# A change to a kernel

A Trainium2 kernel in raw Bass. Each change is traced through the code before it is run; then its result is given, and at the end why.

## The inputs

From the reference program:

~~~python
kernel_name = 'mk_seq_postln_d1_jaxref_r8_44db34'
~~~

The reference program's inputs, by name, type and shape:

~~~text
L0_attn_hidden_states: float32 [2, 1024, 512]
L0_attn_up_w: float32 [128, 512]
L0_attn_gate_w: float32 [128, 512]
L0_attn_local_point: float32 [128]
L0_attn_local_approx_output: float32 [512, 128]
L0_attn_fuse_weight: float32 [512, 128, 6]
L0_attn_discount_factor: float32 [6]
L0_attn_ffn_gate_w: float32 [1248, 512]
L0_attn_ffn_up_w: float32 [1248, 512]
L0_attn_ffn_down_w: float32 [512, 1248]
L0_ffn_c1_w: float32 [16, 512]
L0_ffn_c2_w: float32 [1792, 16]
L0_ffn_w1: float32 [1792, 512]
L0_ffn_w2t: float32 [1792, 512]
~~~

## The kernel

This version passes the check below. Parts that the changes do not touch are left out, as marked.

~~~python
from contextlib import ExitStack, contextmanager
import concourse.bass as bass
from concourse import mybir
F32 = mybir.dt.float32
F16 = mybir.dt.float16
BF16 = mybir.dt.bfloat16
I32 = mybir.dt.int32
U8 = mybir.dt.uint8
ALU = mybir.AluOpType
ACT = mybir.ActivationFunctionType
AX = mybir.AxisListType
ABSMAX = bass.bass_isa.ReduceOp.absmax
P = 128
TOKENS, H, S, G = 2048, 512, 128, 6
F1, F2, RANK, SPARSITY = 1248, 1792, 16, 32
THD, EPS = 2.5, 1e-5
KC = H // P
GT = 512
GROUPS = TOKENS // GT
TPG = GT // P
C1 = -(-F1 // P)
C2 = F2 // P
U1, U2 = C1 // 2, C2 // 2
BLOCKS = F2 // SPARSITY
COPIES = P // RANK
# ... lines 26 to 29 left out
W2_SLOT, W1_SLOT = 2 * H, 3 * H
W2_AT = 0
AUX_AT = W2_AT + C2 * W2_SLOT
# ... lines 33 to 49 stand in the diff
        self.engine, self.sem, self.base, self.n = engine, sem, 0, 0
    def did(self, instruction):
        instruction.then_inc(self.sem, 1)
        self.n += 1
    def settle(self):
        self.engine.wait_ge(self.sem, self.base + self.n)
# ... lines 56 to 63 left out
def program(nc, x, x_t, ug_t, point, discount, fuse_t, w1_all, c1_rep, c2_rep, w2_all, consts, out):
    ctx = ExitStack()
    with ctx:
        def sb(name, shape, dt):
            return ctx.enter_context(nc.sbuf_tensor(name, shape, dt))
        def sem(name):
            return ctx.enter_context(nc.semaphore(name))
        big = sb("big", [P, 2 * BIG_WORDS], F16)
        big16, big32 = big[:, :], big[:, :].bitcast(F32)
        rows = sb("rows", [P, GROUPS * TPG, H], F32)
        xs = sb("xs", [P, GROUPS * 2 * KC * GT], F16)
        work = sb("work", [P, 2 * 3072], F16)
        work32 = work[:, :].bitcast(F32)
        c2_stack = sb("c2_stack", [P, F2], BF16)
        c1_parts = sb("c1_parts", [P, 2 * KC * P], F16)
        const_sb = sb("const_sb", [P, CONST_COLS], F32)
        ident16 = sb("ident16", [P, P], F16)
        rev16 = sb("rev16", [P, SPARSITY], F16)
        winner = sb("winner", [P, GROUPS * TPG, BLOCKS], U8)
        point_sb = sb("point_sb", [P, 1], F32)
# ... lines 84 to 91 stand in the diff
        w_max, w_exp, w_scale, w_inv = sc[:, 28:30], sc[:, 30:32], sc[:, 32:34], sc[:, 34:36]
        gate_out, up_out, down_out = sc[:, 36:40], sc[:, 40:44], sc[:, 44:48]
        spare, hid_out = sc[:, 48:52], sc[:, 52:53]
        factor = sc[:, 53:53 + G]
        c1_part, c1_all, c1_exp, c1_scale, c1_inv = [sc[:, i:i + 1] for i in range(59, 64)]
# ... lines 97 to 109 stand in the diff
            at = 2 * W1_AT + k * 2 * H + part * H
            return lambda a, n: big16[:, bass.ds(s * (2 * W1_SLOT) + (at + a), n)]
        def w2_part(c, k, part):
            at = 2 * W2_AT + k * 2 * H + part * H
            return lambda a, n: big16[:, bass.ds(c * (2 * W2_SLOT) + (at + a), n)]
        def x_part16(g, part, kc, a=0, n=GT):
            return xs[:, bass.ds(g * (2 * KC * GT) + ((part * KC + kc) * GT + a), n)]
# ... lines 117 to 126 stand in the diff
        z_rest = words(a32 + H, P)
        z_hi = big16[:, a16 + 256:a16 + 384].bitcast(BF16)
        z_mid = big16[:, a16 + 384:a16 + 512].bitcast(BF16)
        z_stack = big16[:, a16 + 512:a16 + 640].bitcast(BF16)
# ... lines 131 to 133 left out
        lower16 = words(a32 + H + 1248, P // 2).bitcast(BF16)
# ... lines 135 to 139 left out
        pa, pb, pick_a, pick_b = bank("pa"), bank("pb"), bank("pick_a"), bank("pick_b")
        acc = [bank(f"acc{t}") for t in range(TPG)]
        pick_bank = [pick_a, pick_b]
        fuse_in = [sem(f"fuse_in{i}") for i in range(3)]
        vectors_in, small_in, c2_in = sem("vectors_in"), sem("small_in"), sem("c2_in")
        first_in = [sem(f"first_in{kc}") for kc in range(KC)]
        xt_in = [sem("xt_in0"), sem("xt_in1")]
        rows_in = [sem(f"rows_in{g}") for g in range(GROUPS)]
        w1_in = [sem("w1_in0"), sem("w1_in1")]
# ... lines 149 to 175 stand in the diff
        @block.sync
        def _(sp):
            for kc in range(KC):
                sp.dma_start(ug[:, kc * 2 * S:(kc + 1) * 2 * S], ug_t[:, kc * 2 * S:(kc + 1) * 2 * S]).then_inc(first_in[kc], 16)
                sp.dma_start(xt[0][:, kc * GT:(kc + 1) * GT], x_t[:, kc, 0:GT]).then_inc(first_in[kc], 16)
            def load_xt(g):
                sp.dma_start(xt[g % 2].rearrange("p (k t) -> p k t", k=KC),
                             x_t[:, :, g * GT:(g + 1) * GT]).then_inc(xt_in[g % 2], 16)
            def load_rows(g):
                sp.dma_start(rows[:, g * TPG:(g + 1) * TPG, :],
# ... lines 186 to 198 stand in the diff
                load_rows(1 + i)
                g = 2 + i
                sp.wait_ge(delta_pre_ready, g - 1)
                sp.wait_ge(xlo_ready, g - 1)
# ... lines 203 to 220 left out
        def _(pe):
# ... lines 222 to 228 left out
            def second_product(pair, j, weights, first, last, done=None, free=None):
                for t in range(TPG):
                    if free is not None:
                        pe.wait_ge(banks_added, free(t))
                    if t == 0 or free is not None:
                        apart(pe, tensor_passed)
                    for ap, wp in ((0, 0), (0, 1), (1, 0)):
                        mm = nc.tensor.matmul(acc[t][:, :], act_part(pair, j, ap, t * P, P), weights(wp)(0, H),
                                              start=(first and ap == wp), stop=(last and ap == 1))
# ... lines 238 to 268 stand in the diff
                for part in range(2):
                    for kc in range(KC):
                        mm = nc.tensor.transpose(dst[:, :].bitcast(F16)[:, part * H + kc * P:part * H + (kc + 1) * P],
                                                 x1_part[part][:, kc * P:(kc + 1) * P], ident16[:, :])
                mm.then_inc(x1t_ready, 1)
# ... lines 274 to 304 left out
            def down(g, u, kind, tile=None):
                before = g * U1 + u - 1
                for j in range(2):
# ... lines 308 to 311 left out
                    second_product(before, j, lambda part: w1_part(slot, 2, part), first, last,
                                   done=down_ready if last else None,
                                   free=(lambda t: added(1, g - 1, t)) if first else None)
                    if tile is not None:
                        if j == 0:
# ... lines 317 to 346 stand in the diff
                    c = (u - 1) * 2 + j if kind != "last" else C2 - 2 + j
                    pe.wait_ge(act_lo, N1 + before * 2 + j + 1)
                    first, last = kind == "first" and j == 0, kind == "last" and j == 1
# ... lines 350 to 404 left out
                    unit2(g, 3 * i + 2, z2(tile), none, s(tile, 0), "middle")
                    unit2(g, 3 * i + 3, s(tile, 1), none, s(tile, 2), "middle")
                    if i == 0:
                        unit2(g, 4, s(tile, 3), none, none, "middle")
# ... lines 409 to 419 left out
            for t in range(TPG):
                for j in range(2):
                    for ap, wp in ((0, 0), (0, 1), (1, 0)):
                        mm = nc.tensor.matmul(acc[t][:, :], act_part(before + GROUPS * U1, j, ap, t * P, P),
                                              w2_part(C2 - 2 + j, 1, wp)(0, H), start=False, stop=(j == 1 and ap == 1))
                mm.then_inc(sparse_ready, 1)
# ... lines 426 to 441 stand in the diff
                               scale=x_scale[:, bass.ds(g, 1)]).then_inc(xhi_ready, 1)
            def w1_high(d0, d1):
                for d in range(d0, d1):
                    s = C1 - 1 - d
                    for k in range(3):
                        if d:
# ... lines 448 to 464 stand in the diff
                    n = g * C1 + u * 2 + j
                    act.wait_ge(gate_ready, n + 1)
                    if not start:
                        act.wait_ge(act_lo, n - 1)
                    apart(act, act_passed)
                    act.activation(act32[j], pa[:, :], ACT.Silu, scale=gate_out[:, bass.ds(g, 1)]).then_inc(silu_ready, 1)
# ... lines 471 to 474 left out
                    act.activation(act_part(pair, j, 0), act32[j], ACT.Copy).then_inc(act_hi, 1)
                    if weights is not None and j == 0:
                        w2_high(weights, weights + 1)
                    if tile is not None:
                        if j == 0:
                            x1_high(tile)
# ... lines 481 to 487 stand in the diff
                act.activation(x1_part[0], rows[:, bass.ds(tile, 1), :].rearrange("p a m -> p (a m)"), ACT.Copy,
                               scale=X1_SCALE).then_inc(x1_hi, 1)
            def x1t_copy(g, t, src):
# ... lines 491 to 493 left out
                act.activation(dst[:, :, bass.ds(t * P, P)], src[:, :].bitcast(F16).rearrange("p (k t) -> p k t", k=2 * KC),
                               ACT.Copy).then_inc(x1t_copied, 1)
            def w2_high(c0, c1):
                act.wait_ge(w_scaled, 2)
                with act.Fori(c0, c1) as c:
                    for k in range(2):
                        act.wait_ge(w2_lo, c * 2 + (k + 1))
# ... lines 501 to 511 stand in the diff
                    swiglu(g, u, tile=g * TPG + u - (TPG + 1))
                swiglu(g + 1, 0)
            with act.Fori(1, U1) as u:
# ... lines 515 to 533 left out
            with act.Fori(2, GROUPS) as g:
                with act.Fori(0, U2) as u:
                    hidden(g, u)
        @block.gpsimd
# ... lines 538 to 555 stand in the diff
        @block.vector
        def _(dve):
            v = nc.vector
            steps = Steps(dve, vstep)
            step, settle = steps.did, steps.settle
            dve.sem_inc(banks_added, TPG)
            dve.sem_inc(score_used, PICKS)
            dve.sem_inc(w2_lo, 2)
            def power_scales(m, e, s, inv, signal):
                m, e, s, inv = (a.bitcast(I32) for a in (m, e, s, inv))
                step(v.tensor_scalar(e, m, 0x7F800000, None, ALU.bitwise_and))
                settle()
                step(v.tensor_scalar(e, e, float((127 - 40) << 23), float((127 + 40) << 23), ALU.max, ALU.min))
                settle()
                step(v.tensor_scalar(inv, e, float(-(TOP << 23)), None, ALU.add))
                v.tensor_scalar(s, e, -1.0, float((254 + TOP) << 23), ALU.mult, ALU.add).then_inc(signal, 1)
            def take_tile(tile, t, scalar):
                r = rows[:, bass.ds(tile, 1), :].rearrange("p a m -> p (a m)")
                v.scalar_tensor_tensor(out=r, in0=acc[t][:, :], scalar=scalar, in1=r,
                                       op0=ALU.mult, op1=ALU.add).then_inc(banks_added, 1)
# ... lines 576 to 597 stand in the diff
                v.tensor_reduce(w_part[:, col:col + 1], src[:, i * half:(i + 1) * half], axis=AX.X, op=ALU.max,
                                apply_absolute_value=True).then_inc(max_part, 1)
            def w1_low(d0, d1):
                for d in range(d0, d1):
                    s = C1 - 1 - d
                    for k in range(3):
                        dve.wait_ge(w1_hi, 3 * d + k + 1)
                        v.scalar_tensor_tensor(out=w1_part(s, k, 1)(0, H), in0=w1_raw[:, s * W1_SLOT + k * H:s * W1_SLOT + (k + 1) * H],
                                               scalar=w_scale[:, 0:1], in1=w1_part(s, k, 0)(0, H),
                                               op0=ALU.mult, op1=ALU.subtract).then_inc(w1_lo, 1)
            def scale_phase1():
                dve.wait_ge(max_ready, MAX_ORDER.index(("w", 1)) + 1)
                step(v.tensor_tensor(w_max[:, 0:1], w_all[:, 0:1], w_all[:, 1:2], ALU.max))
                settle()
                power_scales(w_max[:, 0:1], w_exp[:, 0:1], w_scale[:, 0:1], w_inv[:, 0:1], w_scaled)
            def scale_phase1_sums():
                dve.wait_ge(w_scaled, 1)
                dve.wait_ge(x_scaled, GROUPS)
                settle()
                step(v.tensor_scalar(gate_out, x_inv, w_inv[:, 0:1], None, ALU.mult))
                step(v.tensor_scalar(up_out, x_scale, w_scale[:, 0:1], 2.0 ** -59, ALU.mult, ALU.mult))
                settle()
                step(v.scalar_tensor_tensor(out=spare, in0=gate_out, scalar=2.0 ** 59, in1=gate_out, op0=ALU.mult, op1=ALU.mult))
# ... lines 621 to 682 stand in the diff
                dve.wait_ge(silu_ready, n + 1)
                v.scalar_tensor_tensor(out=act32[j], in0=pb[:, :], scalar=up_out[:, bass.ds(g, 1)], in1=act32[j],
                                       op0=ALU.mult, op1=ALU.mult).then_inc(swiglu_ready, 1)
# ... lines 686 to 722 left out
            def x1_low(tile):
                dve.wait_ge(x1_hi, tile + 1)
                v.scalar_tensor_tensor(out=x1_part[1], in0=rows[:, bass.ds(tile, 1), :].rearrange("p a m -> p (a m)"),
                                       scalar=X1_SCALE, in1=x1_part[0], op0=ALU.mult, op1=ALU.subtract).then_inc(x1_lo, 1)
            def stack_z(tile, src):
                dve.wait_ge(z_ready, tile + 1)
# ... lines 729 to 747 stand in the diff
                s = src[:, 0:PICK_COLS].rearrange("p (b j) -> p b j", j=SPARSITY)
                h = hit[b].rearrange("p (b j) -> p b j", j=SPARSITY)
# ... lines 750 to 759 left out
            def w2_low(c0, c1):
                dve.wait_ge(w_scaled, 2)
                with dve.Fori(c0, c1) as c:
                    for k in range(2):
                        dve.wait_ge(w2_hi, c * 2 + (k + 1))
# ... lines 765 to 792 stand in the diff
                swiglu(g, u, 0)
                pick(tile, 1, pick_b)
                if nxt is not None:
                    x1_low(nxt)
                pick(tile, 2, pick_a)
                swiglu(g, u, 1)
                pick(tile, 3, pick_b)
            TILE_STEPS = Z_STEPS + PICKS * PICK_STEPS
            def group1(g):
                moments(g - 1, 1)
                swiglu(g, 1, 0)
                normalise(g - 1, x1_ready)
                swiglu(g, 1, 1)
                x1_low(g * TPG - TPG)
                with steps.loop(2, U1, TILE_STEPS) as u:
                    unit1(g, u, (g - 1) * TPG + (u - 2), (g - 1) * TPG + (u - 1))
# ... lines 809 to 871 left out
def constants():
    import numpy as np
# ... lines 874 to 883 stand in the diff
           L0_ffn_c1_w, L0_ffn_c2_w, L0_ffn_w1, L0_ffn_w2t):
    import numpy as np
# ... lines 886 to 889 left out
    X = a(L0_attn_hidden_states).reshape(TOKENS, H)
# ... lines 891 to 897 left out
    down = padded(a(L0_attn_ffn_down_w), 1).T.reshape(C1, P, H).transpose(1, 0, 2)
    w1 = chunks_first(a(L0_ffn_w1)).reshape(P, C2, H)
    w2 = a(L0_ffn_w2t).reshape(C2, P, H).transpose(1, 0, 2)
    fuse = np.concatenate([a(L0_attn_local_approx_output)[:, :, None], a(L0_attn_fuse_weight)], axis=2)
# ... lines 902 to 911 left out
        "c2_rep": np.tile(a(L0_ffn_c2_w).T, (COPIES, 1)),
# ... lines 913 to 922 left out
~~~

## The check

Each version is built for the chip and then run in the instruction-level simulator with its race detector on. The run must end, and the outputs must be finite and agree with the reference within bounds. A version can fail by a data race, a semaphore race, a deadlock, NaN or inf, wrong values, a read of memory that it has not written, or a refusal by the build. The simulator fills memory that was never written with NaN and refuses most reads of bytes that still belong to an earlier tile.

## Change 1, to the kernel above

~~~diff
--- before.py
+++ after.py
@@ -33,17 +33,19 @@
 AUX_WORDS = 2048
 W1_AT = AUX_AT + AUX_WORDS
 BIG_WORDS = W1_AT + C1 * W1_SLOT
+TERMS = G + 1
+RING = 3
 XT_AT = W2_AT
 FUSE_AT = XT_AT + 2 * KC * GT
-UG_AT = FUSE_AT + (G + 1) * H
+UG_AT = FUSE_AT + (TERMS + 1) * H
 TERM_AT = UG_AT + KC * 2 * S
-DELTA_AT = TERM_AT + (G + 1) * GT
-assert DELTA_AT + 3 * GT <= AUX_AT
+assert TERM_AT + TERMS * GT <= W1_AT - W1_SLOT
 TOP = 13
 X1_SCALE = 2.0 ** 9
 HID_SCALE = 2.0 ** -17
-CONST_COLS = 6 + SPARSITY + P
-MAX_ORDER = [("x", 0), ("c1", 0), ("x", 1), ("w", 0), ("x", 2), ("w", 1), ("x", 3), ("w", 2)]
+CONST_COLS = 4 + SPARSITY + P
+MAX_ORDER = [("x", 0), ("t", 0), ("c1", 0), ("x", 1), ("t", 1), ("w", 0), ("x", 2), ("t", 2), ("w", 1), ("x", 3), ("t", 3),
+             ("w", 2)]
 LOWER = 2.0 ** 34
 class Steps:
     def __init__(self, engine, sem):
@@ -84,8 +86,9 @@
         disc_sb = sb("disc_sb", [P, G], F32)
         sc = sb("sc", [P, 64], F32)
         small = sb("small", [P, 44], F32)
-        slice_mask = [const_sb[:, i:i + 1] for i in range(6)]
-        ident32 = const_sb[:, 6 + SPARSITY:6 + SPARSITY + P]
+        z_later, z_last, c2_later, c2_last = [const_sb[:, i:i + 1] for i in range(4)]
+        rev32 = const_sb[:, 4:4 + SPARSITY]
+        ident32 = const_sb[:, 4 + SPARSITY:4 + SPARSITY + P]
         x_part, x_all = sc[:, 0:4], sc[:, 4:8]
         w_part, w_all = sc[:, 8:12], sc[:, 12:16]
         x_exp, x_scale, x_inv = sc[:, 16:20], sc[:, 20:24], sc[:, 24:28]
@@ -97,13 +100,24 @@
         stats = small[:, 0:24].rearrange("p (t s) -> p t s", t=TPG)
         mv = small[:, 24:32].rearrange("p (t s) -> p t s", t=TPG)
         ve, y, ya = small[:, 32:36], small[:, 36:40], small[:, 40:44]
+        t_part, t_all = small[:, 0:4], small[:, 4:8]
+        t_exp, t_scale, t_inv, t_in = small[:, 8:12], small[:, 12:16], small[:, 16:20], small[:, 20:24]
+        f_part, f_max, f_exp, f_scale, f_inv = small[:, 24:27], small[:, 27:28], small[:, 28:29], small[:, 29:30], small[:, 30:31]
+        fuse_scale = small[:, 31:31 + TERMS]
+        u_max, d_max, d_two, k_two, factor_max = [small[:, i:i + 1] for i in range(38, 43)]
         def words(at, n):
             return big32[:, at:at + n]
         xt = [words(XT_AT + i * KC * GT, KC * GT) for i in range(2)]
-        fuse = [words(FUSE_AT + m * H, H) for m in range(G + 1)]
+        fuse_raw = [words(FUSE_AT + (m + 1) * H, H) for m in range(TERMS)]
         ug = words(UG_AT, KC * 2 * S)
-        term = [words(TERM_AT + m * GT, GT) for m in range(G + 1)]
-        delta, keep, delta_keep = [words(DELTA_AT + i * GT, GT) for i in range(3)]
+        def fuse_part(m, part):
+            at = 2 * (FUSE_AT + m * H) + part * H
+            return big16[:, at:at + H]
+        def term_part(m, part, a=0, n=GT):
+            at = 2 * (TERM_AT + m * GT) + part * GT + a
+            return big16[:, at:at + n]
+        term = [work32[:, i * GT:(i + 1) * GT] for i in range(RING)]
+        delta, keep, delta_keep = [work32[:, (RING + i) * GT:(RING + i + 1) * GT] for i in range(3)]
         w1_raw = words(W1_AT - W1_SLOT, C1 * W1_SLOT)
         w2_raw = words(W2_AT + W2_SLOT, C2 * W2_SLOT)
         def w1_part(s, k, part):
@@ -117,10 +131,11 @@
         act32 = [work32[:, j * GT:(j + 1) * GT] for j in range(2)]
         def act_part(pair, j, part, a=0, n=GT):
             return work[:, bass.ds((pair % 2) * (4 * GT) + (4 * GT + (2 * j + part) * GT + a), n)]
-        c2_raw = work32[:, 0:F2]
-        c2_round = work[:, 2 * F2:3 * F2].bitcast(BF16)
-        assert 3 * F2 <= 6144
-        c1_raw = xs[:, (GROUPS - 1) * 2 * KC * GT:(GROUPS - 1) * 2 * KC * GT + 2 * KC * P].bitcast(F32)
+        def spare_x(g, a, n):
+            return xs[:, g * 2 * KC * GT + a:g * 2 * KC * GT + a + n]
+        c2_raw = spare_x(GROUPS - 2, 0, 2 * F2).bitcast(F32)
+        c1_raw = spare_x(GROUPS - 1, 0, 2 * KC * P).bitcast(F32)
+        c2_round = spare_x(GROUPS - 1, 2 * KC * P, F2).bitcast(BF16)
         a32 = AUX_AT
         x1_part = [big16[:, 2 * a32 + i * H:2 * a32 + (i + 1) * H] for i in range(2)]
         a16 = 2 * (a32 + H)
@@ -149,27 +164,37 @@
         w2_in = [sem("w2_in0"), sem("w2_in1")]
         out_done = sem("out_done")
         u_ready, delta_pre_ready, taylor_ready = sem("u_ready"), sem("delta_pre_ready"), sem("taylor_ready")
+        term_used = sem("term_used")
         gate_ready, up_ready, down_ready = sem("gate_ready"), sem("up_ready"), sem("down_ready")
         x1t_ready, z_ready, score_ready = sem("x1t_ready"), sem("z_ready"), sem("score_ready")
         hid_ready, sparse_ready = sem("hid_ready"), sem("sparse_ready")
-        factor_ready, fuse_scaled, u_copied, xhi_ready = sem("factor_ready"), sem("fuse_scaled"), sem("u_copied"), sem("xhi_ready")
+        factor_ready, fuse_hi, u_copied, xhi_ready = sem("factor_ready"), sem("fuse_hi"), sem("u_copied"), sem("xhi_ready")
+        term_hi, c2_cast = sem("term_hi"), sem("c2_cast")
         silu_ready, act_hi = sem("silu_ready"), sem("act_hi")
         w1_hi, w2_hi = sem("w1_hi"), sem("w2_hi")
         x1_hi, x1t_copied, c1_hi = sem("x1_hi"), sem("x1t_copied"), sem("c1_hi")
-        act_lo, max_ready = sem("act_lo"), sem("max_ready")
+        act_lo, max_ready, term_lo = sem("act_lo"), sem("max_ready"), sem("term_lo")
         vstep = sem("vstep")
         delta_ready, terms_ready, banks_added = sem("delta_ready"), sem("terms_ready"), sem("banks_added")
+        u_measured, term_scaled, fuse_scaled, fuse_lo, c2_rest = [
+            sem(n) for n in ("u_measured", "term_scaled", "fuse_scaled", "fuse_lo", "c2_rest")]
         max_part, x_scaled, w_scaled, xlo_ready = sem("max_part"), sem("x_scaled"), sem("w_scaled"), sem("xlo_ready")
         w1_lo, w2_lo, swiglu_ready = sem("w1_lo"), sem("w2_lo"), sem("swiglu_ready")
         x1_ready, x1_lo, z_stacked, score_used = sem("x1_ready"), sem("x1_lo"), sem("z_stacked"), sem("score_used")
         c1_scaled, c1_lo = sem("c1_scaled"), sem("c1_lo")
+        f_scaled, t_scaled = sem("f_scaled"), sem("t_scaled")
         c2_stacked, mask_ready, rows_out = sem("c2_stacked"), sem("mask_ready"), sem("rows_out")
-        W2_UNIT, W2_FIRST = 5, 2
-        W1_EARLY = 3
+        W2_UNIT, W2_FIRST = 6, 2
+        W1_EARLY, W1_UNIT = 4, 2
         N1 = GROUPS * C1
         def added(phase, g, t):
             return TPG * (1 + GROUPS * phase) + TPG * g + (t + 1)
         act_passed, vector_passed, tensor_passed = sem("act_passed"), sem("vector_passed"), sem("tensor_passed")
+        FUSE_LOADS = ((0, 2), (2, 4), (4, TERMS))
+        def u_bank(g):
+            return (pa, pick_a)[g % 2]
+        def delta_bank(g):
+            return (pb, pick_b)[g % 2]
         def apart(engine, passed):
             engine.sem_inc(passed, 1)
         block = ctx.enter_context(nc.Block())
@@ -186,13 +211,13 @@
                              x[g * GT:(g + 1) * GT, :].rearrange("(t p) m -> p t m", p=P)).then_inc(rows_in[g], 16)
             for dst, src in ((point_sb[:, :], point), (disc_sb[:, :], discount)):
                 sp.dma_start(dst, src).then_inc(vectors_in, 16)
-            for i, (m0, m1) in enumerate(((0, 1), (1, 4), (4, G + 1))):
-                sp.dma_start(words(FUSE_AT + m0 * H, (m1 - m0) * H), fuse_t[:, m0 * H:m1 * H]).then_inc(fuse_in[i], 16)
+            for i, (m0, m1) in enumerate(FUSE_LOADS):
+                sp.dma_start(words(FUSE_AT + (m0 + 1) * H, (m1 - m0) * H), fuse_t[:, m0 * H:m1 * H]).then_inc(fuse_in[i], 16)
+            load_xt(1)
             for dst, src in ((const_sb[:, :], consts), (c1_raw, c1_rep)):
                 sp.dma_start(dst, src).then_inc(small_in, 16)
-            load_xt(1)
+            sp.dma_start(c2_raw, c2_rep).then_inc(c2_in, 16)
             load_rows(0)
-            sp.dma_start(c2_raw, c2_rep).then_inc(c2_in, 16)
             half = C1 // 2 * W1_SLOT
             for i in range(2):
                 sp.dma_start(w1_raw[:, i * half:(i + 1) * half], w1_all[:, i * half:(i + 1) * half]).then_inc(w1_in[i], 16)
@@ -238,31 +263,39 @@
                     if done is not None:
                         mm.then_inc(done, 1)
             ug_v = ug.rearrange("p (k s) -> p k s", k=KC)
-            def phase0(g, i):
-                for dst, col, done in ((pa, 0, u_ready), (pb, S, delta_pre_ready)):
+            def up_and_delta(g):
+                if g:
+                    pe.wait_ge(xt_in[g % 2], (g + 1) // 2 * 16)
+                if g >= 2:
+                    pe.wait_ge(u_copied, g - 1)
+                    pe.wait_ge(delta_ready, g - 1)
+                for dst, col, done in ((u_bank(g), 0, u_ready), (delta_bank(g), S, delta_pre_ready)):
                     for kc in range(KC):
                         if g == 0 and col == 0:
                             pe.wait_ge(first_in[kc], 32)
-                        mm = nc.tensor.matmul(dst[:, :], ug_v[:, kc, col:col + S], xt[i][:, kc * GT:(kc + 1) * GT],
+                        mm = nc.tensor.matmul(dst[:, :], ug_v[:, kc, col:col + S], xt[g % 2][:, kc * GT:(kc + 1) * GT],
                                               start=(kc == 0), stop=(kc == KC - 1))
                     mm.then_inc(done, 1)
-                for m in range(G + 1):
-                    if m == 0:
-                        pe.wait_ge(u_copied, g + 1)
-                        pe.wait_ge(fuse_in[0], 16)
-                        pe.wait_ge(banks_added, g * TPG + TPG)
-                    else:
-                        pe.wait_ge(terms_ready, g * G + m)
-                        pe.wait_ge(fuse_scaled, m)
+            def taylor(g):
+                for m in range(TERMS):
+                    pe.wait_ge(term_lo, g * TERMS + m + 1)
+                    if g == 0:
+                        pe.wait_ge(fuse_lo, m + 1)
                     for t in range(TPG):
-                        mm = nc.tensor.matmul(acc[t][:, :], term[m][:, t * P:(t + 1) * P], fuse[m],
-                                              start=(m == 0), stop=(m == G))
+                        if m == 0:
+                            pe.wait_ge(banks_added, g * TPG + t + 1)
+                        for tp, fp in ((0, 0), (0, 1), (1, 0)):
+                            mm = nc.tensor.matmul(acc[t][:, :], term_part(m, tp, t * P, P), fuse_part(m, fp),
+                                                  start=(m == 0 and tp == fp), stop=(m == G and tp == 1))
                         if m == G:
                             mm.then_inc(taylor_ready, 1)
+                    if m < G:
+                        mm.then_inc(term_used, 1)
+            up_and_delta(0)
             for g in range(GROUPS):
-                if g:
-                    pe.wait_ge(xt_in[g % 2], (g + 1) // 2 * 16)
-                phase0(g, g % 2)
+                if g + 1 < GROUPS:
+                    up_and_delta(g + 1)
+                taylor(g)
             def transposes(tile, dst, free):
                 pe.wait_ge(x1_lo, tile + 1)
                 pe.wait_ge(score_used, free)
@@ -317,30 +350,34 @@
                             transposes(tile, pick_a, tile * PICKS + 3)
                         else:
                             z_product(tile, g - 1, u - 1, pick_b, tile * PICKS + 4)
-            pe.wait_ge(xlo_ready, GROUPS)
-            pe.wait_ge(c1_lo, 1)
-            pe.wait_ge(c2_stacked, 1)
-            pe.wait_ge(banks_added, added(0, GROUPS - 1, TPG - 1))
-            pe.wait_ge(w1_lo, 3 * 2)
-            pe.wait_ge(u_copied, GROUPS)
-            pe.wait_ge(delta_ready, GROUPS)
-            unit1(0, 0, start=True)
-            pe.wait_ge(w1_lo, 3 * C1)
-            def group1(g, picks):
-                t = (lambda u: (g - 1) * TPG + (u - 1)) if picks else (lambda u: None)
+            def group1(g):
+                def t(u):
+                    return (g - 1) * TPG + (u - 1)
                 unit1(g, 1)
                 down(g, 1, "first", t(1))
                 with pe.Fori(2, U1) as u:
                     unit1(g, u, t(u - 1))
                     down(g, u, "middle", t(u))
-            group1(0, False)
+            pe.wait_ge(xlo_ready, 1)
+            pe.wait_ge(u_copied, GROUPS)
+            pe.wait_ge(delta_ready, GROUPS)
+            for u in range(U1):
+                pe.wait_ge(w1_lo, 3 * 2 * (u + 1))
+                unit1(0, u, start=(u == 0))
+                if u == 1:
+                    pe.wait_ge(banks_added, added(0, GROUPS - 1, TPG - 1))
+                if u:
+                    down(0, u, "first" if u == 1 else "middle")
+            pe.wait_ge(c1_lo, 1)
+            pe.wait_ge(c2_stacked, 1)
+            pe.wait_ge(xlo_ready, GROUPS)
             unit1(1, 0)
             down(1, 0, "last")
             with pe.Fori(1, GROUPS - 1) as g:
-                group1(g, True)
+                group1(g)
                 unit1(g + 1, 0, g * TPG - 1)
                 down(g + 1, 0, "last")
-            group1(GROUPS - 1, True)
+            group1(GROUPS - 1)
             def second2(g, u, kind, after_first):
                 before = g * U2 + u - 1
                 for j in range(2):
@@ -426,16 +463,30 @@
         @block.scalar
         def _(act):
             act.wait_ge(vectors_in, 16 * 2)
-            def copy_u(g):
+            act.activation(factor, disc_sb[:, :], ACT.Exp, scale=-1.0).then_inc(factor_ready, 1)
+            def fuse_high(m):
+                if m:
+                    act.wait_ge(fuse_lo, m)
+                act.activation(fuse_part(m, 0), fuse_raw[m], ACT.Copy, scale=fuse_scale[:, m:m + 1]).then_inc(fuse_hi, 1)
+            def terms_high(g):
                 act.wait_ge(u_ready, g + 1)
-                act.activation(term[0], pa[:, :], ACT.Copy).then_inc(u_copied, 1)
-            act.activation(factor, disc_sb[:, :], ACT.Exp, scale=-1.0).then_inc(factor_ready, 1)
-            act.wait_ge(factor_ready, 1)
-            for m in range(1, G + 1):
-                act.wait_ge(fuse_in[1 + (m > 3)], 16)
-                if m == 3:
-                    copy_u(0)
-                act.activation(fuse[m], fuse[m], ACT.Copy, scale=factor[:, m - 1:m]).then_inc(fuse_scaled, 1)
+                act.wait_ge(term_scaled, g + 1)
+                if g:
+                    act.wait_ge(term_lo, g * TERMS + 1 - RING)
+                act.activation(term[g * TERMS % RING], u_bank(g)[:, :], ACT.Copy, scale=t_in[:, g:g + 1]).then_inc(u_copied, 1)
+                for m in range(TERMS):
+                    n = g * TERMS + m
+                    if m:
+                        act.wait_ge(terms_ready, g * G + m)
+                    else:
+                        act.wait_ge(u_copied, g + 1)
+                    if g and m < G:
+                        act.wait_ge(term_used, (g - 1) * G + m + 1)
+                    elif g:
+                        act.wait_ge(taylor_ready, g * TPG)
+                    act.activation(term_part(m, 0), term[n % RING], ACT.Copy).then_inc(term_hi, 1)
+                    if g == 0:
+                        fuse_high(m)
             def x_hi(g, i):
                 act.wait_ge(x_scaled, g + 1)
                 act.activation(xs[:, bass.ds(g * (2 * KC * GT), KC * GT)], xt[i], ACT.Copy,
@@ -448,17 +499,21 @@
                             act.wait_ge(w1_lo, 3 * (d - 1) + k + 1)
                         act.activation(w1_part(s, k, 0)(0, H), w1_raw[:, s * W1_SLOT + k * H:s * W1_SLOT + (k + 1) * H],
                                        ACT.Copy, scale=w_scale[:, 0:1]).then_inc(w1_hi, 1)
+            act.wait_ge(fuse_scaled, 1)
             for g in range(GROUPS):
-                if g:
-                    copy_u(g)
-                x_hi(g, g % 2)
+                terms_high(g)
                 if g == 0:
                     act.wait_ge(c1_scaled, 1)
                     act.activation(c1_parts[:, 0:KC * P], c1_raw, ACT.Copy, scale=c1_scale).then_inc(c1_hi, 1)
-                if g == 2:
-                    act.wait_ge(w_scaled, 1)
-                    w1_high(0, W1_EARLY)
-            w1_high(W1_EARLY, C1)
+                    act.wait_ge(c2_in, 16)
+                    act.activation(c2_round, c2_raw, ACT.Copy).then_inc(c2_cast, 1)
+                    act.wait_ge(c2_rest, 1)
+                    act.activation(c2_round, c2_raw, ACT.Copy).then_inc(c2_cast, 1)
+                if g >= 2:
+                    act.wait_ge(c2_stacked, 1)
+                x_hi(g, g % 2)
+            act.wait_ge(w_scaled, 1)
+            w1_high(0, W1_EARLY)
             def swiglu(g, u, start=False, tile=None, weights=None):
                 pair = g * U1 + u
                 for j in range(2):
@@ -481,7 +536,7 @@
                         else:
                             x1t_copy(g - 1, u - 1, pick_a)
                 if weights is not None:
-                    w2_high(weights + W2_FIRST, min(weights + W2_UNIT, C2))
+                    w2_high(weights + W2_FIRST, W2_UNIT if weights == 0 else C2)
             def x1_high(tile):
                 act.wait_ge(x1_ready, tile + 1)
                 apart(act, act_passed)
@@ -501,11 +556,11 @@
                         apart(act, act_passed)
                         act.activation(w2_part(c, k, 0)(0, H), big32[:, bass.ds(c * W2_SLOT + (W2_AT + W2_SLOT + k * H), H)],
                                        ACT.Copy, scale=w_scale[:, 1:2]).then_inc(w2_hi, 1)
-            swiglu(0, 0, start=True)
-            with act.Fori(1, 3) as u:
-                swiglu(0, u)
-            for i in range(3):
-                swiglu((3 + i) // U1, (3 + i) % U1, weights=i * W2_UNIT)
+            for u in range(U1):
+                swiglu(0, u, start=(u == 0), weights=0 if u == U1 - 1 else None)
+                if u < 3:
+                    w1_high(W1_EARLY + u * W1_UNIT, W1_EARLY + (u + 1) * W1_UNIT)
+            swiglu(1, 0, weights=W2_UNIT)
             act.wait_ge(w2_lo, 2 * C2 + 2)
             with act.Fori(1, GROUPS - 1) as g:
                 with act.Fori(1, U1) as u:
@@ -538,18 +593,25 @@
         def _(pool):
             def reduce_max(i):
                 what, col = MAX_ORDER[i]
-                part, whole = {"x": (x_part, x_all), "w": (w_part, w_all), "c1": (c1_part, c1_all)}[what]
+                part, whole = {"x": (x_part, x_all), "t": (t_part, t_all), "w": (w_part, w_all), "c1": (c1_part, c1_all)}[what]
                 pool.wait_ge(max_part, i + 1)
                 nc.gpsimd.partition_all_reduce(whole[:, col:col + 1], part[:, col:col + 1], P, ABSMAX).then_inc(max_ready, 1)
             def low(pair, j, n):
                 pool.wait_ge(act_hi, n + 1)
                 nc.gpsimd.tensor_tensor(act_part(pair, j, 1), act32[j], act_part(pair, j, 0), ALU.subtract).then_inc(act_lo, 1)
-            for i in range(7):
+            def terms_low(g):
+                for m in range(TERMS):
+                    n = g * TERMS + m
+                    pool.wait_ge(term_hi, n + 1)
+                    nc.gpsimd.tensor_tensor(term_part(m, 1), term[n % RING], term_part(m, 0), ALU.subtract).then_inc(term_lo, 1)
+            for i in range(len(MAX_ORDER) - 1):
                 reduce_max(i)
+                if MAX_ORDER[i][0] == "t":
+                    terms_low(MAX_ORDER[i][1])
             with pool.Fori(0, 3) as u:
                 for j in range(2):
                     low(u, j, u * 2 + j)
-            reduce_max(7)
+            reduce_max(len(MAX_ORDER) - 1)
             with pool.Fori(3, GROUPS * (U1 + U2)) as u:
                 for j in range(2):
                     low(u, j, u * 2 + j)
@@ -576,22 +638,14 @@
             def small_constants():
                 dve.wait_ge(small_in, 16 * 2)
                 step(v.tensor_copy(ident16[:, :], ident32))
-                step(v.tensor_copy(rev16[:, :], const_sb[:, 6:6 + SPARSITY]))
+                step(v.tensor_copy(rev16[:, :], rev32))
             def stack_c2():
-                dve.wait_ge(c2_in, 16)
-                for i in range(3):
-                    step(v.tensor_copy(c2_round, c2_raw))
-                    settle()
-                    if i == 0:
-                        step(v.tensor_scalar(c2_stack[:, :], c2_round, slice_mask[3], None, ALU.mult))
-                    else:
-                        ins = v.scalar_tensor_tensor(out=c2_stack[:, :], in0=c2_round, scalar=slice_mask[3 + i],
-                                                     in1=c2_stack[:, :], op0=ALU.mult, op1=ALU.add)
-                        step(ins) if i == 1 else ins.then_inc(c2_stacked, 1)
-                    if i < 2:
-                        step(v.tensor_tensor(c2_raw, c2_raw, c2_round, ALU.subtract))
-                        settle()
-                dve.wait_ge(c2_stacked, 1)
+                dve.wait_ge(c2_cast, 1)
+                v.scalar_tensor_tensor(out=c2_raw, in0=c2_round, scalar=c2_later, in1=c2_raw,
+                                       op0=ALU.mult, op1=ALU.add).then_inc(c2_rest, 1)
+                dve.wait_ge(c2_cast, 2)
+                v.scalar_tensor_tensor(out=c2_stack[:, :], in0=c2_round, scalar=c2_last, in1=c2_raw,
+                                       op0=ALU.mult, op1=ALU.add).then_inc(c2_stacked, 1)
             def weights_max(i, src, halves, col):
                 dve.wait_ge(halves[i], 16)
                 half = src.shape[1] // 2
@@ -621,62 +675,128 @@
                 settle()
                 step(v.tensor_scalar(down_out, spare, w_inv[:, 0:1], None, ALU.mult))
                 settle()
-            for g in range(GROUPS):
-                i = g % 2
+            def fuse_max(i):
+                m0, m1 = FUSE_LOADS[i]
+                dve.wait_ge(fuse_in[i], 16)
+                step(v.tensor_reduce(f_part[:, i:i + 1], words(FUSE_AT + (m0 + 1) * H, (m1 - m0) * H), axis=AX.X, op=ALU.max,
+                                     apply_absolute_value=True))
+            def scale_fuse():
+                dve.wait_ge(factor_ready, 1)
+                step(v.tensor_reduce(factor_max, factor, axis=AX.X, op=ALU.max))
+                step(v.tensor_reduce(f_max, f_part, axis=AX.X, op=ALU.max))
+                settle()
+                step(v.scalar_tensor_tensor(out=f_max, in0=factor_max, scalar=1.0, in1=f_max, op0=ALU.max, op1=ALU.mult))
+                settle()
+                power_scales(f_max, f_exp, f_scale, f_inv, f_scaled)
+                dve.wait_ge(f_scaled, 1)
+                step(v.tensor_copy(fuse_scale[:, 0:1], f_scale))
+                v.tensor_scalar(fuse_scale[:, 1:TERMS], factor, f_scale, None, ALU.mult).then_inc(fuse_scaled, 1)
+            def x_max(g):
                 if g == 0:
                     for kc in range(KC):
                         dve.wait_ge(first_in[kc], 32)
                 else:
-                    dve.wait_ge(xt_in[i], 16 * ((g + 1) // 2))
-                v.tensor_reduce(x_part[:, g:g + 1], xt[i], axis=AX.X, op=ALU.max,
+                    dve.wait_ge(xt_in[g % 2], 16 * ((g + 1) // 2))
+                v.tensor_reduce(x_part[:, g:g + 1], xt[g % 2], axis=AX.X, op=ALU.max,
                                 apply_absolute_value=True).then_inc(max_part, 1)
+            def measure(g):
+                dve.wait_ge(u_ready, g + 1)
+                step(v.tensor_reduce(u_max, u_bank(g)[:, :], axis=AX.X, op=ALU.max, apply_absolute_value=True))
                 dve.wait_ge(vectors_in, 16 * 2)
                 dve.wait_ge(delta_pre_ready, g + 1)
-                v.tensor_scalar(delta, pb[:, :], point_sb[:, 0:1], None, ALU.subtract).then_inc(delta_ready, 1)
+                v.tensor_scalar(delta, delta_bank(g)[:, :], point_sb[:, 0:1], None, ALU.subtract).then_inc(delta_ready, 1)
                 dve.wait_ge(delta_ready, g + 1)
-                dve.wait_ge(u_copied, g + 1)
-                v.tensor_tensor(term[1], term[0], delta, ALU.mult).then_inc(terms_ready, 1)
+                step(v.tensor_reduce(d_max, delta, axis=AX.X, op=ALU.max, apply_absolute_value=True))
+            def bound_terms(g):
+                settle()
+                step(v.tensor_scalar(k_two, d_max, THD, 1.0, ALU.min, ALU.max))
+                step(v.tensor_tensor(d_two, d_max, d_max, ALU.mult))
+                settle()
+                step(v.tensor_tensor(k_two, k_two, k_two, ALU.mult))
+                step(v.tensor_tensor(d_two, d_two, d_two, ALU.mult))
+                settle()
+                step(v.scalar_tensor_tensor(out=d_two, in0=d_two, scalar=1.0, in1=k_two, op0=ALU.max, op1=ALU.mult))
+                settle()
+                step(v.scalar_tensor_tensor(out=d_two, in0=d_two, scalar=f_inv, in1=u_max, op0=ALU.mult, op1=ALU.mult))
+                settle()
+                v.tensor_copy(t_part[:, g:g + 1], d_two).then_inc(max_part, 1)
+            def scale_terms(g):
+                dve.wait_ge(max_ready, MAX_ORDER.index(("t", g)) + 1)
+                power_scales(t_all[:, g:g + 1], t_exp[:, g:g + 1], t_scale[:, g:g + 1], t_inv[:, g:g + 1], t_scaled)
+                dve.wait_ge(t_scaled, g + 1)
+                v.tensor_tensor(t_in[:, g:g + 1], t_scale[:, g:g + 1], f_inv, ALU.mult).then_inc(term_scaled, 1)
+            def keep_delta():
                 step(v.scalar_tensor_tensor(out=keep, in0=delta, scalar=-THD, in1=delta, op0=ALU.is_ge, op1=ALU.mult))
                 settle()
                 step(v.scalar_tensor_tensor(out=delta_keep, in0=delta, scalar=THD, in1=keep, op0=ALU.is_le, op1=ALU.mult))
-                for m in range(2, G + 1):
-                    dve.wait_ge(terms_ready, g * G + m - 1)
+            def make_terms(g):
+                for m in range(1, TERMS):
+                    n = g * TERMS + m
+                    if m == 1:
+                        dve.wait_ge(u_copied, g + 1)
+                    else:
+                        dve.wait_ge(terms_ready, g * G + m - 1)
+                    if n >= RING:
+                        dve.wait_ge(term_lo, n + 1 - RING)
                     if m == 5:
                         settle()
-                    v.tensor_tensor(term[m], term[m - 1], delta_keep if m == 5 else delta, ALU.mult).then_inc(terms_ready, 1)
-                    if m == 3:
-                        dve.wait_ge(max_ready, MAX_ORDER.index(("x", g)) + 1)
-                        power_scales(x_all[:, g:g + 1], x_exp[:, g:g + 1], x_scale[:, g:g + 1], x_inv[:, g:g + 1], x_scaled)
+                    v.tensor_tensor(term[n % RING], term[(n - 1) % RING], delta_keep if m >= 5 else delta,
+                                    ALU.mult).then_inc(terms_ready, 1)
+                    if g == 0:
+                        fuse_low(m - 1)
+                if g == 0:
+                    fuse_low(G)
+            def fuse_low(m):
+                dve.wait_ge(fuse_hi, m + 1)
+                v.scalar_tensor_tensor(out=fuse_part(m, 1), in0=fuse_raw[m], scalar=fuse_scale[:, m:m + 1], in1=fuse_part(m, 0),
+                                       op0=ALU.mult, op1=ALU.subtract).then_inc(fuse_lo, 1)
+            def x_low(g):
                 dve.wait_ge(xhi_ready, g + 1)
                 lo = xs[:, ((g * 2 + 1) * KC) * GT:((g * 2 + 2) * KC) * GT]
                 hi = xs[:, (g * 2 * KC) * GT:((g * 2 + 1) * KC) * GT]
-                v.scalar_tensor_tensor(out=lo, in0=xt[i], scalar=x_scale[:, g:g + 1], in1=hi,
+                v.scalar_tensor_tensor(out=lo, in0=xt[g % 2], scalar=x_scale[:, g:g + 1], in1=hi,
                                        op0=ALU.mult, op1=ALU.subtract).then_inc(xlo_ready, 1)
-                if g == 0:
-                    small_constants()
-                    v.tensor_reduce(c1_part, c1_raw, axis=AX.X, op=ALU.max, apply_absolute_value=True).then_inc(max_part, 1)
-                    dve.wait_ge(max_ready, 2)
-                    power_scales(c1_all, c1_exp, c1_scale, c1_inv, c1_scaled)
-                    dve.wait_ge(c1_hi, 1)
-                    v.scalar_tensor_tensor(out=c1_parts[:, KC * P:2 * KC * P], in0=c1_raw, scalar=c1_scale,
-                                           in1=c1_parts[:, 0:KC * P], op0=ALU.mult, op1=ALU.subtract).then_inc(c1_lo, 1)
-                if g == 1:
-                    stack_c2()
-                    weights_max(0, w1_raw, w1_in, 0)
-                if g == 2:
-                    weights_max(1, w1_raw, w1_in, 1)
-                    scale_phase1()
-                    w1_low(0, W1_EARLY)
-                if g == 3:
-                    scale_phase1_sums()
-                    w1_low(W1_EARLY, C1 - 1)
+            def prepare_c1():
+                v.tensor_reduce(c1_part, c1_raw, axis=AX.X, op=ALU.max, apply_absolute_value=True).then_inc(max_part, 1)
+                dve.wait_ge(max_ready, MAX_ORDER.index(("c1", 0)) + 1)
+                power_scales(c1_all, c1_exp, c1_scale, c1_inv, c1_scaled)
+                dve.wait_ge(c1_hi, 1)
+                v.scalar_tensor_tensor(out=c1_parts[:, KC * P:2 * KC * P], in0=c1_raw, scalar=c1_scale,
+                                       in1=c1_parts[:, 0:KC * P], op0=ALU.mult, op1=ALU.subtract).then_inc(c1_lo, 1)
+            def take_taylor(g):
                 dve.wait_ge(rows_in[g], 16)
                 for t in range(TPG):
                     dve.wait_ge(taylor_ready, g * TPG + t + 1)
-                    take_tile(g * TPG + t, t, 1.0)
-            w1_low(C1 - 1, C1)
-            dve.wait_ge(w1_lo, 3 * C1)
-            step(v.tensor_scalar(lower16, ident32, -LOWER, None, ALU.mult))
+                    take_tile(g * TPG + t, t, t_inv[:, g:g + 1])
+            for g in range(GROUPS):
+                x_max(g)
+                if g == 0:
+                    fuse_max(0)
+                measure(g)
+                if g == 0:
+                    fuse_max(1)
+                    fuse_max(2)
+                    scale_fuse()
+                bound_terms(g)
+                keep_delta()
+                scale_terms(g)
+                power_scales(x_all[:, g:g + 1], x_exp[:, g:g + 1], x_scale[:, g:g + 1], x_inv[:, g:g + 1], x_scaled)
+                make_terms(g)
+                if g == 0:
+                    small_constants()
+                    prepare_c1()
+                    stack_c2()
+                if g < 2:
+                    x_low(g)
+                if g:
+                    take_taylor(g - 1)
+                    if g < 3:
+                        weights_max(g - 1, w1_raw, w1_in, g - 1)
+                if g == 2:
+                    scale_phase1()
+            scale_phase1_sums()
+            w1_low(0, W1_EARLY)
+            take_taylor(GROUPS - 1)
             def swiglu(g, u, j):
                 n = g * C1 + u * 2 + j
                 dve.wait_ge(up_ready, n + 1)
@@ -729,19 +849,13 @@
                 z = src[:, 0:P]
                 step(v.tensor_copy(z_hi, z))
                 settle()
-                step(v.tensor_tensor(z_rest, z, z_hi, ALU.subtract))
+                step(v.scalar_tensor_tensor(out=z_rest, in0=z_hi, scalar=z_later, in1=z, op0=ALU.mult, op1=ALU.add))
                 settle()
                 step(v.tensor_copy(z_mid, z_rest))
                 settle()
-                step(v.tensor_tensor(z_rest, z_rest, z_mid, ALU.subtract))
-                settle()
-                step(v.tensor_scalar(z_stack, z_rest, slice_mask[2], None, ALU.mult))
-                settle()
-                step(v.scalar_tensor_tensor(out=z_stack, in0=z_mid, scalar=slice_mask[1], in1=z_stack, op0=ALU.mult, op1=ALU.add))
-                settle()
-                v.scalar_tensor_tensor(out=z_stack, in0=z_hi, scalar=slice_mask[0], in1=z_stack,
+                v.scalar_tensor_tensor(out=z_stack, in0=z_mid, scalar=z_last, in1=z_rest,
                                        op0=ALU.mult, op1=ALU.add).then_inc(z_stacked, 1)
-            Z_STEPS, PICK_STEPS = 6, 3
+            Z_STEPS, PICK_STEPS = 3, 3
             def pick(tile, k, src):
                 q = tile * PICKS + k
                 b = k % 2
@@ -765,28 +879,42 @@
                         v.scalar_tensor_tensor(out=w2_part(c, k, 1)(0, H), in0=big32[:, bass.ds(c * W2_SLOT + (W2_AT + W2_SLOT + k * H), H)],
                                                scalar=w_scale[:, 1:2], in1=w2_part(c, k, 0)(0, H),
                                                op0=ALU.mult, op1=ALU.subtract).then_inc(w2_lo, 1)
-            for u in range(3):
-                for j in range(2):
-                    swiglu(0, u, j)
-                    if u:
-                        i = 2 * (u - 1) + j
-                        dve.wait_ge(w2_in[u - 1], 16)
-                        quarter = C2 * W2_SLOT // 4
-                        step(v.tensor_reduce(x_part[:, i:i + 1], w2_raw[:, i * quarter:(i + 1) * quarter], axis=AX.X,
-                                             op=ALU.max, apply_absolute_value=True))
-            settle()
-            v.tensor_reduce(w_part[:, 2:3], x_part, axis=AX.X, op=ALU.max).then_inc(max_part, 1)
-            dve.wait_ge(max_ready, len(MAX_ORDER))
-            power_scales(w_all[:, 2:3], w_exp[:, 1:2], w_scale[:, 1:2], w_inv[:, 1:2], w_scaled)
-            settle()
-            step(v.scalar_tensor_tensor(out=hid_out, in0=w_inv[:, 1:2], scalar=2.0 ** 8, in1=w_inv[:, 1:2],
-                                        op0=ALU.mult, op1=ALU.mult))
-            for i in range(3):
-                g, u, c = (3 + i) // U1, (3 + i) % U1, i * W2_UNIT
-                swiglu(g, u, 0)
-                w2_low(c, c + W2_FIRST)
-                swiglu(g, u, 1)
-                w2_low(c + W2_FIRST, min(c + W2_UNIT, C2))
+            def w2_max(i):
+                dve.wait_ge(w2_in[i // 2], 16)
+                quarter = C2 * W2_SLOT // 4
+                step(v.tensor_reduce(x_part[:, i:i + 1], w2_raw[:, i * quarter:(i + 1) * quarter], axis=AX.X,
+                                     op=ALU.max, apply_absolute_value=True))
+            def scale_phase2():
+                settle()
+                v.tensor_reduce(w_part[:, 2:3], x_part, axis=AX.X, op=ALU.max).then_inc(max_part, 1)
+                dve.wait_ge(max_ready, len(MAX_ORDER))
+                power_scales(w_all[:, 2:3], w_exp[:, 1:2], w_scale[:, 1:2], w_inv[:, 1:2], w_scaled)
+                settle()
+                dve.wait_ge(w_scaled, 2)
+                step(v.scalar_tensor_tensor(out=hid_out, in0=w_inv[:, 1:2], scalar=2.0 ** 8, in1=w_inv[:, 1:2],
+                                            op0=ALU.mult, op1=ALU.mult))
+            for u in range(U1):
+                c = (u - (U1 - 1)) * W2_UNIT
+                swiglu(0, u, 0)
+                if u == U1 - 1:
+                    w2_low(c, c + W2_FIRST)
+                swiglu(0, u, 1)
+                if u == 0:
+                    x_low(2)
+                    x_low(3)
+                if u < 3:
+                    w1_low(W1_EARLY + u * W1_UNIT, W1_EARLY + (u + 1) * W1_UNIT)
+                if u in (2, 3):
+                    w2_max(2 * u - 4)
+                    w2_max(2 * u - 3)
+                if u == 3:
+                    scale_phase2()
+                if u == U1 - 1:
+                    w2_low(c + W2_FIRST, c + W2_UNIT)
+            swiglu(1, 0, 0)
+            w2_low(W2_UNIT, W2_UNIT + W2_FIRST)
+            swiglu(1, 0, 1)
+            w2_low(W2_UNIT + W2_FIRST, C2)
             def unit1(g, u, tile, nxt=None):
                 stack_z(tile, pick_b)
                 pick(tile, 0, pick_a)
@@ -874,10 +1002,11 @@
     c = np.zeros((P, CONST_COLS), np.float32)
     for p in range(P):
         piece = p // RANK
-        c[p, piece // 3] = 1
-        c[p, 3 + piece % 3] = 1
-    c[:, 6:6 + SPARSITY] = np.arange(SPARSITY, 0, -1)
-    c[:, 6 + SPARSITY:] = np.eye(P)
+        for at, cut in ((0, piece // 3), (2, piece % 3)):
+            c[p, at] = -1.0 if cut >= 1 else 0.0
+            c[p, at + 1] = -1.0 if cut == 2 else 0.0
+    c[:, 4:4 + SPARSITY] = np.arange(SPARSITY, 0, -1)
+    c[:, 4 + SPARSITY:] = np.eye(P)
     return c
 def kernel(L0_attn_hidden_states, L0_attn_up_w, L0_attn_gate_w, L0_attn_local_point, L0_attn_local_approx_output,
            L0_attn_fuse_weight, L0_attn_discount_factor, L0_attn_ffn_gate_w, L0_attn_ffn_up_w, L0_attn_ffn_down_w,
~~~

### Trace

1. Hunks in order.
- Constants: TERMS=7, RING=3, FUSE/UG/TERM layout, CONST_COLS=148, MAX_ORDER gains four "t" entries.
- Names: z and c2 masks, rev32, scalars laid over `small`. `term` ring and `delta`, `keep`, `delta_keep` move to `work32`. c1/c2 staging moves to `xs`.
- Semaphores: term_used, fuse_hi, fuse_lo, term_hi, term_lo, c2_cast, c2_rest and others. u_bank and delta_bank alternate.
- SP: load order. PE: fp16 split Taylor products, group 0 unrolled.
- ACT: terms_high, fuse_high, w1_high split. Pool: terms_low, 12 reductions.
- DVE: phase 0 rewritten, the block ending with the `lower16` write removed, z slices shortened, w1/w2 conversion regrouped.
- Host: mask constants.

2. Space. XT 0..4096, FUSE 4096..8192, UG 8192..9216, TERM 9216..12800, below W1_AT - W1_SLOT = 14848. The ring and three deltas take 6*512 = 3072 words, exactly `work32`. `small` ends at column 42 of 44. The layout closes.

3. Does the fuse shift destroy raw data? Part m occupies FUSE_AT+m*512, which is raw m-1. `fuse_high(m)` waits `fuse_lo, m`, so raw m-1 has been read. m=0 writes the free first slot. Closed.

4. Ring reuse. For n=3, DVE writes slot 0 after `term_lo, n + 1 - RING` = 1, so Pool and, before it, ACT have read term 0. For g=1, ACT writes n=7 (slot 1) after term_lo 5. DVE's read of term 4 ended with terms_ready 5, and ACT had waited for terms_ready 6. For g=3, m=6, n=27: term_lo 25. term_part of m=0, g=1 waits term_used 1. m=6 waits taylor_ready 4. Both match PE's increments of 6 and 4 per group. Closed.

5. Can phase 0 deadlock? Pool's order x0, t0, c1, x1, t1, w0, x2, t2, w1, x3, t3, w2 equals DVE's max_part order. Pool enters terms_low(0) before c1. Its seven inputs come from ACT, interleaved with fuse_high, and DVE's make_terms(0) gives terms_ready up to 6 and fuse_lo up to 7 before `prepare_c1`. PE's up_and_delta(2) needs load_xt(2), which waits xlo_ready 1, given in DVE's g=0. load_xt(3) needs xlo_ready 2, whose x_hi(1) follows terms_high(1), fed by term_used from taylor(0). That was issued before. No cycle.

6. Staging in `xs`. c2_raw covers group 2 elements 0..3584. c1_raw and c2_round cover group 3 elements 0..2816. ACT waits `c2_stacked, 1` before x_hi(2) and x_hi(3). DVE's c1_lo stands ahead of the c2 instructions on DVE, whose queue the Trainium skill's ScalarE/VectorE/GpSimdE notes on PSUM give as strict FIFO. x_low(2) follows xhi_ready 3. Closed.

7. Masking. `delta_keep if m >= 5` against only m==5: term 5 is already zero where masked, so multiplying by either gives the same term 6. The scales also match: s and inv have exponent fields summing to 254, product 1, so t_in times fuse_scale yields t_scale, undone by t_inv in take_taylor.

8. w1 order in phase 1. PE waits 6, 12, 18, 24, 30. DVE gives 12 from w1_low(0,4), then 18, 24, 30 after units 0, 1, 2. Unit u's swiglu needs only its own slots, so unit 2 at 18 runs before w1_low(8,10). ACT repeats the order. w2_max(0) stands after w1_low(8,10), so a w2 load that waits for w1 can finish. The waits before that load are left out.

9. z stacking. The masks give z for cut 0, z-z_hi for cut 1, and z-z_hi-z_mid for cut 2, rounded on output. Steps are z_hi, z_rest, z_mid: three, equal to Z_STEPS. Closed.

10. What left with the removed DVE block? The old tail was `w1_low(C1 - 1, C1)`, `dve.wait_ge(w1_lo, 3 * C1)`, `step(v.tensor_scalar(lower16, ident32, -LOWER, None, ALU.mult))`. w1_low(9,10) returns in the u=2 trip. No added line writes `lower16`: small_constants writes only ident16 and rev16, and after w1_low(8,10) only w2_max follows. Yet `lower16 = words(a32 + H + 1248, P // 2).bitcast(BF16)` and LOWER stay. Its readers stand in left-out lines, but a negative scaled identity prepared in BF16 is most likely an operand of a PE product that lowers values.

11. What do those bytes hold? 14336+512+1248 = 16096..16160. w1_raw slot 0 is 14848..16384 and its k=2 row 15872..16384, so they hold fp32 raw down weights. w1_part(0) begins at 16384 and w2_raw ends at 15360, so neither overwrites them. The bytes were written by DMA and consumed before w1_lo 30, which PE waits for, so neither unwritten memory nor a race explains the result.

12. Read as BF16, each fp32 splits into a high half, a plausible weight, and a low half of mantissa bits. About 1 in 256 such low halves has an all-ones exponent. With 64*128 = 8192 of them, about 32 are NaN or inf, and others are enormous. A product that contracts over partitions turns NaN times 0 into NaN, reaching the values of many tokens.

13. Weighing: the new ring, staging and semaphores close. The missing `lower16` write is met on every schedule at the first use of `lower16`. The forecast is nonfinite values on the way. Finite wrong values would be the alternative if comparisons swallowed them.

Verdict before the run: it produces NaN or inf (chance of passing: 10 in 100).

### Result

The version failed with a data race.

~~~text
RaceCondition: Single-core race (core 0)
READ(small) without proper synchronization with prior op WRITE(small) which is DVE instruction #6, but this READ is only synchronized with DVE instructions through #4.
Prior Instruction I-6657 : DVE TensorReduce wait:S[fuse_in1]>=16 out=[dt.float32@small_set+25:[[44, 128], [1, 1]]] in=[dt.float32@big_set+5632:[[31744, 128], [1, 1024]]] op=AluOpType.max axis=AxisListType.X apply_absolute_value=True  update:S[vstep]++1
Current Instruction I-6662 : DVE TensorReduce out=[dt.float32@small_set+27:[[44, 128], [1, 1]]] in=[dt.float32@small_set+24:[[44, 128], [1, 3]]] op=AluOpType.max axis=AxisListType.X  update:S[vstep]++1
~~~

## Trying a fix

The message names a DVE read of `small` columns 24 to 26 into column 27: `scale_fuse` reducing `f_part` into `f_max`. The prior write is to column 25, `fuse_max(1)`. Counting DVE instructions gives x_max(0) 1, fuse_max(0) 2, u_max 3, delta 4, d_max 5, fuse_max(1) 6 and fuse_max(2) 7. The last wait on DVE's own work is `delta_ready`, so order reaches only #4; #6 and #7 are both open, because `factor_ready` is an ACT count. The added `f_max` line set it off. It needs a `settle()` in front, which covers both partial maxima at once. The other added reductions and products already follow a settle or a wait on their producer. Apart from this race, the `lower16` write that steps 10 to 12 miss has no printed replacement; it goes back after `scale_phase2()`, whose first settle covers w1_low's reads of those bytes.

~~~diff
--- before.py
+++ after.py
@@ -684,4 +684,5 @@
                 dve.wait_ge(factor_ready, 1)
                 step(v.tensor_reduce(factor_max, factor, axis=AX.X, op=ALU.max))
+                settle()
                 step(v.tensor_reduce(f_max, f_part, axis=AX.X, op=ALU.max))
                 settle()
@@ -910,4 +911,5 @@
                 if u == 3:
                     scale_phase2()
+                    step(v.tensor_scalar(lower16, ident32, -LOWER, None, ALU.mult))
                 if u == U1 - 1:
                     w2_low(c + W2_FIRST, c + W2_UNIT)
~~~

The settle waits for every counted step, #6 and #7 included, and each is already issued, so it cannot deadlock. The restored write comes after all 30 w1_lo conversions and before the first pick tile; its step is counted outside the dynamic loops, so TILE_STEPS stays true. The remaining risks are a left-out w2 load wait that no longer covers the later x_low reads of xt, and a further race in the long new phase 0. The printed waits otherwise close. Chance of passing: 70 in 100.

The patched version passed the check.

The run confirms that the patch as a whole passes the check; it was not run on a chip. `settle()` cures the missing order. It also makes `f_max` wait for `factor_max`, an operation it does not read, but the `settle()` after it waits for that anyway, so nothing of the change is given up. The restored `lower16` write was not tested alone: the run does not show that it was needed. No other printed place needs mending.

## Why change 1 failed

The deciding rule comes from the message: order on the DVE queue does not order a write before a read; the read needs a wait that covers the writer, or an explicit drain. `step` only increments `vstep`; in this kernel `settle()` or another counted wait gives the order. Before the change these lines did not exist: ACT scaled the fuse rows by `factor`, after `factor_ready`, and nothing reduced partial maxima of them.

The Trainium skill's VectorE page agrees that DRAIN does not make a same-engine read-after-write safe. It also measured, for its cases, that one intervening DVE op removes the staleness, and `factor_max` stands between the last partial maximum and `f_max`. Harm on a chip is therefore unclear.

For `lower16` the rule is that a table needs its write after the last read of the raw data under it and before its first use. That the use still exists rests on left-out lines, so this fault is likely, not shown by a run.

The trace in hindsight. No step visited `scale_fuse`. Step 7 used `f_scale` and `f_inv` for arithmetic only, and step 5 checked cross-engine order. Following `step(v.tensor_reduce(f_max, f_part, axis=AX.X, op=ALU.max))` back to its three writers and looking for a `settle()` between would have shown the gap; the next instruction, which reads `f_max`, does have one in front of it.

Step 6 closed the c1 read on strict FIFO alone, which is issue order. Better support is that the message counts a later DVE increment as covering earlier instructions, so `c2_stacked` covers the c1 read as well.

Steps 10 and 11 found that the `lower16` write had gone. The patched version restores the `tensor_scalar` in the u=3 trip, after `scale_phase2()`, whose first `settle()` stands in for the old `dve.wait_ge(w1_lo, 3 * C1)`. The NaN predicted in step 12 was not run. The race lies earlier, in phase 0, so step 13 ranked a later fault first. Its weighing left out the `vstep` order of the new reductions, which does not close, and its forecast of NaN or inf was not what the check reported. Step 1 also miscounted: `CONST_COLS = 4 + SPARSITY + P` is 4 + 32 + 128 = 164, not 148, and it said that the c1 staging moves to `xs`, where `c1_raw` already stood before the change. Neither has a bearing on the result.

To carry over. When a change adds Vector instructions that read what earlier Vector instructions wrote, trace every column of each input to its writer and require a wait that covers that writer, or an explicit drain, even within one engine's queue.
